# A change to a kernel

A Trainium2 kernel in Tile for eight cores. Each change is traced through the code before it is run; then its result is given, and at the end why.

## The inputs

From the reference program:

~~~python
kernel_name = 'mk_seq_postln_d1_jaxref_r4_b77ff8'
~~~

The reference program's inputs, by name, type and shape, before any split over the cores:

~~~text
L0_attn_x: bfloat16 [4, 1024, 256]
L0_attn_W_in: bfloat16 [256, 1160]
L0_attn_conv_w: bfloat16 [640, 4]
L0_attn_conv_b: bfloat16 [640]
L0_attn_dt_bias: bfloat16 [8]
L0_attn_A_log: bfloat16 [8]
L0_attn_D: bfloat16 [8]
L0_attn_norm_w: bfloat16 [512]
L0_attn_W_out: bfloat16 [512, 256]
L0_ffn_sg: bfloat16 [704, 256]
L0_ffn_su: bfloat16 [704, 256]
L0_ffn_sd: bfloat16 [256, 704]
L0_ffn_rg: bfloat16 [7, 704, 256]
L0_ffn_ru: bfloat16 [7, 704, 256]
L0_ffn_rd: bfloat16 [7, 256, 704]
L0_ffn_wr: bfloat16 [7, 256]
L0_ffn_rb: bfloat16 [7]
~~~

## The kernel

This version passes the check below. Parts that the changes do not touch are left out, as marked.

~~~python
import contextlib
import concourse.bass as bass
import concourse.tile as tile
from concourse import mybir
from concourse.dve_ops import TENSOR_MUL_SAT
from concourse.replica_groups import PhysicalAddress, get_dma_mask_from_physical, logical_to_physical_core_id
F32 = mybir.dt.float32
BF = mybir.dt.bfloat16
I32 = mybir.dt.int32
U32 = mybir.dt.uint32
ACT = mybir.ActivationFunctionType
ALU = mybir.AluOpType
GROUPS = [list(range(8))]
def input_shard_spec():
    return {}
def kernel(tc, ins, outs):
    nc = tc.nc
    V, S, G, T, SP = nc.vector, nc.scalar, nc.gpsimd, nc.tensor, nc.sync
    out = outs[0]
    x_d = ins["L0_attn_x"][:, :, :].flatten_outer_dims()
    with tc.sbuf_pool(name="glob", bufs=1) as gp, tc.psum_pool(name="ps", bufs=1) as pp, contextlib.ExitStack() as stack:
        mstack = contextlib.ExitStack()
# ... lines 23 to 25 left out
        def mm_ps(shape=(128, 512), dt=F32, name="mm"):
            return pp.tile(list(shape), dt, name=name, tag="mm", bufs=4)
        def tp_ps(shape=(128, 512), dt=BF, name="tp"):
            return pp.tile(list(shape), dt, name=name, tag="tp", bufs=2)
        def d_ps(shape=(128, 1024), dt=F32, name="dps"):
            return pp.tile(list(shape), dt, name=name, tag="d", bufs=1)
        epst = gp.tile([128, 1], F32, name="epst")
        def rsq(dst, src, scale=1.0):
            t = wp.tile([128, 1], F32, name="rsqt")
            S.activation(out=t[:], in_=src, func=ACT.Ln, bias=epst[:], scale=scale)
            S.activation(out=dst[:], in_=t[:], func=ACT.Exp, scale=-0.5)
        ET = mybir.EngineType
        stack.enter_context(contextlib.nullcontext())
        ordered = contextlib.ExitStack()
        ordered.enter_context(tc.manual_schedule(engines={ET.PE, ET.Activation, ET.DVE, ET.Pool}))
        idb = gp.tile([128, 128], BF, name="idb")
        G.memset(idb[:], 1.0)
        G.affine_select(out=idb[:], in_=idb[:], pattern=[[-1, 128]], base=0, channel_multiplier=1, compare_op=ALU.is_equal, fill=0.0)
        cbr = cp.tile([128, 640], BF, name="cbr")
        V.memset(cbr[:], 0.0)
        S.preload_act_table_set("natural_log_exp_and_others")
        pid_sp = SP.partition_id()
        cw = cp.tile([128, 5, 4], BF, name="cw")
        S.dma_start(out=cw[:], in_=ins["L0_attn_conv_w"][:, :].rearrange("(t p) k -> p t k", p=128))
        W = bp.tile([128, 2, 1160], BF, name="W")
        Win = ins["L0_attn_W_in"][:, :].rearrange("(k p) n -> p k n", p=128)
        S.dma_start(out=W[:, :, 512:1160], in_=Win[:, :, 512:1160])
        dtb8 = cp.tile([128, 8], BF, name="dtb8")
        S.dma_start(out=dtb8[:], in_=ins["L0_attn_dt_bias"][:].partition_broadcast(128))
        xt = bp.tile([128, 4, 256], BF, name="xt")
        SP.dma_start(out=xt[:], in_=x_d[bass.ds(pid_sp * 512, 512), :].rearrange("(c p) d -> p c d", p=128))
        hal = cp.tile([3, 256], BF, name="hal")
        hb = (pid_sp // 2) * 1024 + (pid_sp % 2) * 509
        SP.dma_start(out=hal[:], in_=x_d[bass.ds(hb, 3), :])
        pidi = cp.tile([128, 1], U32, name="pidi")
        SP.dma_start(out=pidi[:], in_=nc.partition_id_tensor[:, :].partition_broadcast(128))
        alog = cp.tile([128, 8], BF, name="alog")
        SP.dma_start(out=alog[:], in_=ins["L0_attn_A_log"][:].partition_broadcast(128))
        SP.dma_start(out=cbr[0:1, :], in_=ins["L0_attn_conv_b"][:].unsqueeze(0))
        D8 = cp.tile([128, 8], BF, name="D8")
        SP.dma_start(out=D8[:], in_=ins["L0_attn_D"][:].partition_broadcast(128))
        egu = [gp.tile([128, 8, 1408], BF, name=f"egu{k}") for k in range(2)]
        edn = gp.tile([128, 8, 1536], BF, name="edn")
        hall = gp.tile([128, 8, 256], BF, name="hall")
        SP.dma_start(out=W[:, :, 0:512], in_=Win[:, :, 0:512])
        nas = [bp.tile([128, 2, 1536], BF, name=f"na{i}") for i in range(3)]
# ... lines 72 to 74 left out
        shared = [ins[k] for k in ("L0_ffn_sg", "L0_ffn_su", "L0_ffn_sd")]
        def own_load(i, a, dst, part):
            if i == 2:
                SP.dma_start(out=dst.rearrange("p (k i) -> p k i", k=2)[:, :, 0:704], in_=a.rearrange("(k p) i -> p k i", p=128))
            elif part == 0:
                SP.dma_start(out=dst.rearrange("p (t h) -> p t h", t=6)[:, 0:5, :], in_=a[0:640, :].rearrange("(t p) h -> p t h", p=128))
            else:
                SP.dma_start(out=dst.rearrange("p (t h) -> p t h", t=6)[0:64, 5, :], in_=a[640:704, :])
        order = [(0, 0), (1, 0), (0, 1), (1, 1), (2, 0)]
        for i, part in order:
# ... lines 85 to 87 left out
        ga, ua = (nas[i][:, 0, :].rearrange("p (t h) -> p t h", t=6) for i in range(2))
        da = nas[2][:, 0, :].rearrange("p (k i) -> p k i", k=2)
        Wo = bp.tile([128, 4, 256], BF, name="Wo")
        SP.dma_start(out=Wo[:], in_=ins["L0_attn_W_out"][:, :].rearrange("(k p) n -> p k n", p=128))
        nw = cp.tile([128, 4], BF, name="nw")
        SP.dma_start(out=nw[:], in_=ins["L0_attn_norm_w"][:].rearrange("(k p) -> p k", p=128))
        V.memset(epst[:], 1e-5)
        mhalf = gp.tile([128, 1], F32, name="mhalf")
        V.memset(mhalf[:], -0.5)
        onesb = gp.tile([128, 128], BF, name="onesb")
        V.memset(onesb[:], 1.0)
        rb8 = gp.tile([128, 8], BF, name="rb8")
        V.memset(rb8[:], -1e30)
        SP.dma_start(out=rb8[:, 0:7], in_=ins["L0_ffn_rb"][:].partition_broadcast(128))
        wr = gp.tile([128, 256], BF, name="wr")
        V.memset(wr[:], 0.0)
        SP.dma_start(out=wr[0:7, :], in_=ins["L0_ffn_wr"][:, :])
        pio = cp.tile([128, 1], I32, name="pio")
        G.iota(pio[:], pattern=[[0, 1]], base=0, channel_multiplier=1)
        iof = gp.tile([128, 8], F32, name="iof")
        G.iota(iof[:], pattern=[[1, 8]], base=0, channel_multiplier=0, allow_small_or_imprecise_dtypes=True)
        hio3 = cp.tile([128, 8, 128], BF, name="hio")
        hio = hio3[:]
        G.iota(hio, pattern=[[1, 8], [0, 128]], base=0, channel_multiplier=0, allow_small_or_imprecise_dtypes=True)
        mgu = [gp.tile([128, 11, 128], BF, name=f"mgu{k}") for k in range(2)]
        mdn = gp.tile([128, 6, 256], BF, name="mdn")
        G.memset(mdn[64:128, 5, :], 0.0)
        idf = cp.tile([128, 128], F32, name="idf")
        G.tensor_copy(out=idf[:], in_=idb[:])
        e127 = cp.tile([128, 128], F32, name="e127")
        G.memset(e127[:], 1.0)
        G.affine_select(out=e127[:], in_=e127[:], pattern=[[0, 128]], base=-127, channel_multiplier=1, compare_op=ALU.is_equal, fill=0.0)
        maskt = cp.tile([128, 4, 128], BF, name="maskt")
        G.memset(maskt[:], 0.0)
        G.affine_select(out=maskt[:], in_=maskt[:], pattern=[[0, 4], [1, 128]], base=0, channel_multiplier=-1, compare_op=ALU.is_ge, fill=-1e38)
        pb = cp.tile([128, 7], I32, name="pb")
        sh_and = dict(op0=ALU.arith_shift_right, op1=ALU.bitwise_and)
        V.tensor_scalar(out=pb[:, 0:1], in0=pio[:], scalar1=7, scalar2=None, op0=ALU.bitwise_and)
        V.tensor_scalar(out=pb[:, 1:2], in0=pio[:], scalar1=3, scalar2=3, **sh_and)
        V.tensor_scalar(out=pb[:, 2:3], in0=pio[:], scalar1=5, scalar2=None, op0=ALU.arith_shift_right)
        V.tensor_scalar(out=pb[:, 3:4], in0=pio[:], scalar1=3, scalar2=None, op0=ALU.bitwise_and)
        V.tensor_scalar(out=pb[:, 4:5], in0=pio[:], scalar1=3, scalar2=1, **sh_and)
        V.tensor_scalar(out=pb[:, 5:6], in0=pio[:], scalar1=4, scalar2=1, **sh_and)
        V.tensor_scalar(out=pb[:, 6:7], in0=pio[:], scalar1=2, scalar2=1, **sh_and)
        pf = cp.tile([128, 7], F32, name="pf")
        V.tensor_copy(out=pf[:], in_=pb[:])
        mO, m23 = pf[:, 4:5], pf[:, 5:6]
        pinv = cp.tile([128, 2], F32, name="pinv")
        V.tensor_scalar(out=pinv[:], in0=pf[:, 4:6], scalar1=-1.0, scalar2=1.0, op0=ALU.mult, op1=ALU.add)
        mE, m01 = pinv[:, 0:1], pinv[:, 1:2]
        qs = cp.tile([128, 2], F32, name="qs")
        V.scalar_tensor_tensor(out=qs[:, 0:1], in0=pf[:, 2:3], scalar=2.0, in1=pf[:, 6:7], op0=ALU.mult, op1=ALU.add)
        V.scalar_tensor_tensor(out=qs[:, 1:2], in0=pf[:, 1:2], scalar=-100.0, in1=qs[:, 0:1], op0=ALU.mult, op1=ALU.add)
        m4 = cp.tile([128, 4], F32, name="m4")
        chm = cp.tile([128, 4], F32, name="chm")
        chA = cp.tile([128, 4], F32, name="chA")
        chB = cp.tile([128, 4], F32, name="chB")
        V.tensor_scalar(out=m4[:], in0=iof[:, 0:4], scalar1=pf[:, 3:4], scalar2=None, op0=ALU.is_equal)
        V.tensor_scalar(out=chm[:], in0=iof[:, 0:4], scalar1=pf[:, 2:3], scalar2=None, op0=ALU.is_equal)
        V.tensor_scalar(out=chA[:], in0=chm[:], scalar1=m23, scalar2=-1.0, op0=ALU.mult, op1=ALU.mult)
        V.tensor_scalar(out=chB[:], in0=chm[:], scalar1=m01, scalar2=None, op0=ALU.mult)
        d8 = cp.tile([128, 8], F32, name="d8")
        V.tensor_scalar(out=d8[:], in0=iof[:], scalar1=pf[:, 0:1], scalar2=None, op0=ALU.is_equal)
        xT = bp.tile([128, 2, 516], BF, name="xT")
        warm = mm_ps(name="warm")
        for i in range(8):
            T.matmul(warm[:].rearrange("p (a b) -> p a b", a=4), lhsT=idb[:], rhs=idb[:].unsqueeze(1).to_broadcast([128, 4, 128]), start=True, stop=True)
        cwf = cp.tile([128, 5, 4], F32, name="cwf")
        V.tensor_copy(out=cwf[:], in_=cw[:])
        dg = bp.tile([128, 5, 4, 128], BF, name="dg")
        def diag(ts, eng):
            for t in ts:
                for k in range(4):
                    if eng is S:
                        S.activation(out=dg[:, t, k, :], in_=idb[:], func=ACT.Copy, scale=cwf[:, t, k:k + 1])
                    else:
                        eng.tensor_scalar(out=dg[:, t, k, :], in0=idb[:], scalar1=cwf[:, t, k:k + 1], scalar2=None, op0=ALU.mult)
        diag((4, 0), V)
        diag((1, 2), S)
        diag((3,), G)
        Wdt = cp.tile([128, 2, 4, 8], BF, name="Wdt")
        for kt in range(2):
            V.tensor_copy(out=Wdt[:, kt], in_=W[:, kt, 1152:1160].unsqueeze(1).to_broadcast([128, 4, 8]))
        for kt in range(2):
            ps = tp_ps(name="xtp")
            for c in range(4):
                T.transpose(ps[:, c * 128:(c + 1) * 128], xt[:, c, kt * 128:(kt + 1) * 128], idb[:])
            V.tensor_copy(out=xT[:, kt, 3:515], in_=ps[:])
        pdt = mm_ps(shape=(128, 128), name="pdt")
        for c in range(4):
            for kt in range(2):
                T.matmul(pdt[32 * c:32 * c + 32, :], lhsT=Wdt[:, kt].rearrange("p r h -> p (r h)"), rhs=xT[:, kt, 3 + 128 * c:131 + 128 * c], start=(kt == 0), stop=(kt == 1))
        t8 = cp.tile([128, 8], F32, name="t8")
        dtb = cp.tile([128, 1], F32, name="dtb")
        V.tensor_tensor(out=t8[:], in0=d8[:], in1=dtb8[:], op=ALU.mult)
        V.reduce_sum(out=dtb[:], in_=t8[:], axis=mybir.AxisListType.X)
        pidh = cp.tile([128, 1], I32, name="pidh")
        half = cp.tile([128, 1], F32, name="half")
        hm = cp.tile([3, 256], BF, name="hm")
        ph = tp_ps(shape=(128, 2, 4), name="htp")
        V.tensor_scalar(out=pidh[:], in0=pidi[:].bitcast(I32), scalar1=1, scalar2=None, op0=ALU.bitwise_and)
        V.tensor_copy(out=half[:], in_=pidh[:])
        V.tensor_scalar(out=hm[:], in0=hal[:], scalar1=half[0:3, :], scalar2=None, op0=ALU.mult)
        def ct(name, dt=F32):
            return cp.tile([128, 128], dt, name=name)
        Xc = bp.tile([128, 5, 516], BF, name="Xc")
        def inproj_ch(t):
            px = mm_ps(name="pxc")
            for kt in range(2):
                T.matmul(px[:], lhsT=W[:, kt, 512 + 128 * t:640 + 128 * t], rhs=xT[:, kt, 3:515], start=(kt == 0), stop=(kt == 1))
            if t not in (2, 3):
                S.activation(out=Xc[:, t, 3:515], in_=px[:], func=ACT.Copy)
            return px
        av = ct("av")
        S.activation(out=av[:], in_=pdt[:], func=ACT.Abs, bias=dtb[:])
        vp = ct("vp")
        V.tensor_scalar(out=vp[:], in0=pdt[:], scalar1=dtb[:], scalar2=0.0, op0=ALU.add, op1=ALU.max)
        ee = ct("ee")
        S.activation(out=ee[:], in_=av[:], func=ACT.Exp, scale=-1.0)
        lnw = ct("lnw")
        S.activation(out=lnw[:], in_=ee[:], func=ACT.Ln, bias=1.0)
        t8b = cp.tile([128, 8], F32, name="t8b")
        alg = cp.tile([128, 1], F32, name="alg")
        V.tensor_tensor(out=t8b[:], in0=d8[:], in1=alog[:], op=ALU.mult)
        V.reduce_sum(out=alg[:], in_=t8b[:], axis=mybir.AxisListType.X)
        eA = cp.tile([128, 1], F32, name="eA")
        S.activation(out=eA[:], in_=alg[:], func=ACT.Exp)
        inproj_ch(4)
        inproj_ch(0)
        for kt in range(2):
            T.transpose(ph[:, kt, 0:3], hm[:, kt * 128:(kt + 1) * 128], idb[0:3, 0:3])
        V.tensor_copy(out=xT[:, :, 0:3], in_=ph[:, :, 0:3])
        inproj_ch(1)
        phx = tp_ps(shape=(128, 5, 4), dt=F32, name="phx")
        for t in range(5):
            for kt in range(2):
                T.matmul(phx[:, t, 0:3], lhsT=W[:, kt, 512 + 128 * t:640 + 128 * t], rhs=xT[:, kt, 0:3], start=(kt == 0), stop=(kt == 1))
        pxc2 = inproj_ch(2)
        pxc3 = inproj_ch(3)
        ue = ct("ue")
        V.tensor_scalar(out=ue[:], in0=ee[:], scalar1=-0.5, scalar2=1.0, op0=ALU.mult, op1=ALU.add)
        V.tensor_mul(out=ue[:], in0=ue[:], in1=ee[:])
        V.tensor_max(out=ue[:], in0=ue[:], in1=lnw[:])
        dt = ct("dt")
        V.tensor_add(out=dt[:], in0=ue[:], in1=vp[:])
        cum = ct("cum")
        V.tensor_tensor_scan(out=cum[:], data0=dt[:], data1=vp[:], initial=0.0, op0=ALU.add, op1=ALU.max)
        negA = cp.tile([128, 1], F32, name="negA")
        V.tensor_scalar(out=negA[:], in0=eA[:], scalar1=-1.0, scalar2=None, op0=ALU.mult)
        cend = cp.tile([128, 1], F32, name="cend")
        V.tensor_scalar(out=cend[:], in0=cum[:, 127:128], scalar1=negA[:], scalar2=None, op0=ALU.mult)
        ec = ct("ec")
        S.activation(out=ec[:], in_=cum[:], func=ACT.Exp, scale=negA[:])
        dec = ct("dec")
        S.activation(out=dec[:], in_=cum[:], func=ACT.Exp, scale=eA[:], bias=cend[:])
        S.preload_act_table_set("silu_and_others")
        V.tensor_copy(out=Xc[:, :, 0:3], in_=phx[:, :, 0:3])
        V.tensor_copy(out=Xc[:, 2, 3:515], in_=pxc2[:])
        V.tensor_copy(out=Xc[:, 3, 3:515], in_=pxc3[:])
        rm = cp.tile([128, 4], F32, name="rm")
        V.tensor_scalar(out=rm[:], in0=iof[:, 0:4], scalar1=pf[:, 1:2], scalar2=None, op0=ALU.is_equal)
        t4 = ct("t4")
        V.tensor_scalar(out=t4[:], in0=dt[:], scalar1=rm[:, 1:2], scalar2=None, op0=ALU.mult)
        V.scalar_tensor_tensor(out=t4[:], in0=ec[:], scalar=rm[:, 0:1], in1=t4[:], op0=ALU.mult, op1=ALU.add)
        V.tensor_mul(out=dec[:], in0=dec[:], in1=dt[:])
        V.scalar_tensor_tensor(out=t4[:], in0=dec[:], scalar=rm[:, 2:3], in1=t4[:], op0=ALU.mult, op1=ALU.add)
        tm = cp.tile([128, 4, 4, 8], F32, name="tm")
        cd = cp.tile([128, 4, 4], F32, name="cd")
        cpd = cp.tile([128, 4, 4], F32, name="cpd")
        def wtrans(dst, blocks, eng):
            ps = mm_ps(shape=(128, 1024), dt=BF, name="wtp")
            off = 0
            np_ = 128
            for (a, n) in blocks:
                kk, mp = a.shape[0], a.shape[1]
                np_ = min(np_, mp)
                T.transpose(ps[0:mp, off:off + n], a, idb[0:kk, 0:kk])
                off += n
            if eng is S:
                S.activation(out=dst, in_=ps[0:np_, 0:off], func=ACT.Copy)
            else:
                V.tensor_copy(out=dst, in_=ps[0:np_, 0:off])
        def wtrans_gu(kt, e0, e1):
            hs = slice(kt * 128, kt * 128 + 128)
            wtrans(mgu[kt][:, 0:8, :].rearrange("p a b -> p (a b)"), [(w[:, j, hs], 128) for j in range(4) for w in (ga, ua)], e0)
            wtrans(mgu[kt][:, 8:11, :].rearrange("p a b -> p (a b)"), [(w[:, 4, hs], 128) for w in (ga, ua)] + [(w[0:64, 5, hs], 64) for w in (ga, ua)], e1)
        def wtrans_dn():
            wtrans(mdn[:, 0:4, :].rearrange("p a b -> p (a b)"), [(da[:, k, i * 128:(i + 1) * 128], 128) for i in range(4) for k in (0, 1)], S)
            wtrans(mdn[:, 4, :], [(da[:, k, 512:640], 128) for k in (0, 1)], V)
            wtrans(mdn[0:64, 5, :], [(da[:, k, 640:704], 128) for k in (0, 1)], V)
        zs = bp.tile([128, 4, 512], BF, name="zs")
        xs = bp.tile([128, 4, 512], BF, name="xs")
        pc4 = bp.tile([128, 4, 4, 128], BF, name="pc4")
        bcs, cT, gsb, bT = pc4[:, 0], pc4[:, 1], pc4[:, 2], pc4[0:64, 3]
        xdt = bp.tile([128, 4, 512], BF, name="xdt")
        xw = bp.tile([128, 4, 512], BF, name="xw")
        hl = bp.tile([128, 4, 256], F32, name="hl")
        hbuf = bp.tile([128, 256], BF, name="hbuf")
        cTs = bp.tile([128, 4, 4, 128], BF, name="cTs")
        Mt = bp.tile([128, 4, 8, 128], BF, name="Mt")
        Ms = [Mt[:, c] for c in range(4)]
        def conv(c, mid=None):
            pbc = tp_ps(shape=(128, 128), dt=F32, name="pbc")
            T.matmul(pbc[:], lhsT=onesb[:], rhs=cbr[:, 512:640], start=True, stop=False)
            for k in range(4):
                T.matmul(pbc[:], lhsT=Xc[:, 4, 128 * c + k:128 * c + k + 128], rhs=dg[:, 4, k, :], start=False, stop=(k == 3))
            px = mm_ps(name="px")
            T.matmul(px[:], lhsT=onesb[:], rhs=cbr[:, 0:512], start=True, stop=False, skip_group_check=True)
            for t in range(4):
                if t == 2 and mid:
                    mid()
                for k in range(4):
                    T.matmul(px[:, 128 * t:128 * t + 128], lhsT=Xc[:, t, 128 * c + k:128 * c + k + 128], rhs=dg[:, t, k, :], start=False, stop=(k == 3), skip_group_check=True)
            S.activation(out=bcs[:, c, :], in_=pbc[:], func=ACT.Silu)
            S.activation(out=xs[:, c, :], in_=px[:], func=ACT.Silu)
        def zproj(c):
            pz = mm_ps(name="pz")
            for kt in range(2):
                T.matmul(pz[:], lhsT=xT[:, kt, 3 + 128 * c:131 + 128 * c], rhs=W[:, kt, 0:512], start=(kt == 0), stop=(kt == 1))
            S.activation(out=zs[:, c, :], in_=pz[:], func=ACT.Silu)
        def decay(c):
            halves = [d_ps()] if c % 2 == 0 else [mm_ps(name="dm0"), mm_ps(name="dm1")]
            for hh in range(2):
                o = halves[0][:, hh * 512:hh * 512 + 512] if c % 2 == 0 else halves[hh][:]
                T.matmul(o, lhsT=lhc[:, c, :], rhs=rhD[:, 4 * hh:4 * hh + 4, :].rearrange("p a b -> p (a b)"), start=True, stop=False)
                T.matmul(o, lhsT=idb[:], rhs=maskt[:].rearrange("p a b -> p (a b)"), start=False, stop=True)
            for i, t in enumerate(halves):
                w = 1024 // len(halves)
                S.activation(out=Ms[c].rearrange("p h t -> p (h t)")[:, i * w:(i + 1) * w], in_=t[:], func=ACT.Exp)
        def mulM(c):
            V.tensor_tensor(out=Ms[c], in0=Ms[c], in1=gsb[:, c, :].unsqueeze(1).to_broadcast([128, 8, 128]), op=ALU.mult)
        def post1(c):
            pb_ = tp_ps(shape=(128, 128), name="bctp")
            T.transpose(pb_[:], bcs[:, c, :], idb[:])
            V.tensor_copy(out=bT[:, c, :], in_=pb_[0:64, :])
            V.tensor_copy(out=cT[0:64, c, :], in_=pb_[64:128, :])
            V.tensor_copy(out=cT[64:128, c, :], in_=pb_[64:128, :])
        def state(c):
            pst = mm_ps(shape=(128, 256), name="pst")
            T.matmul(pst[0:64, :], lhsT=bcs[:, c, 0:64], rhs=xw[:, c, 0:256], start=True, stop=True)
            T.matmul(pst[64:128, :], lhsT=bcs[:, c, 0:64], rhs=xw[:, c, 256:512], start=True, stop=True)
            if c == 0:
                V.tensor_copy(out=hl[:, 1, :], in_=pst[:])
            else:
                hv = wp.tile([128, 256], F32, name="hv")
                V.tensor_tensor(out=hv[:].rearrange("p (h d) -> p h d", h=4), in0=hl[:, c, :].rearrange("p (h d) -> p h d", h=4), in1=cd[:, c, :].unsqueeze(2).to_broadcast([128, 4, 64]), op=ALU.mult)
                V.tensor_tensor(out=(hl[:, c + 1, :] if c < 3 else hbuf[:]), in0=hv[:], in1=pst[:], op=ALU.add)
        def scores(c):
            pg = tp_ps(shape=(128, 128), dt=F32, name="pg")
            T.matmul(pg[:], lhsT=bT[:, c, :], rhs=cT[0:64, c, :], start=True, stop=True)
            V.tensor_copy(out=gsb[:, c, :], in_=pg[:])
        def scaled_c(c):
            pe_ = mm_ps(name="pec")
            T.matmul(pe_[:], lhsT=selE[:, 2 * c:2 * c + 2, :].rearrange("p a b -> p (a b)"), rhs=ecd[:].rearrange("p a b -> p (a b)"), start=True, stop=True)
            V.tensor_tensor(out=cTs[:, c], in0=pe_[:].rearrange("p (h t) -> p h t", h=4), in1=cT[:, c, :].unsqueeze(1).to_broadcast([128, 4, 128]), op=ALU.mult)
        def xwt(c):
            G.tensor_tensor(out=xw[:, c, :].rearrange("p (h d) -> p h d", h=8), in0=xs[:, c, :].rearrange("p (h d) -> p h d", h=8), in1=tm[:, c, 2, :].unsqueeze(2).to_broadcast([128, 8, 64]), op=ALU.mult)
        hcs = xT[:].rearrange("p k n -> p (k n)")[:, 0:1024].rearrange("p (c n) -> p c n", c=4)
        def hstart(c):
            if c == 0:
                V.tensor_scalar(out=hcs[:, 0, :], in0=hall[:, bass.ds((pid_v // 2) * 2, 1), :].squeeze(1), scalar1=half[:], scalar2=None, op0=ALU.mult)
                return
            hv2 = wp.tile([128, 256], F32, name="hv")
            eng = V if c == 1 else G
            eng.tensor_tensor(out=hv2[:].rearrange("p (h d) -> p h d", h=4), in0=hcs[:, 0, :].rearrange("p (h d) -> p h d", h=4), in1=cpd[:, c, :].unsqueeze(2).to_broadcast([128, 4, 64]), op=ALU.mult)
            eng.tensor_tensor(out=hcs[:, c, :], in0=hv2[:], in1=hl[:, c, :], op=ALU.add)
        def wt1():
            wtrans_gu(1, S, S)
            return cc.remote_dma_broadcast_einops(egu[1][:], mgu[1][:].rearrange("p a b -> p (a b)"), remote_sem=cc.sems[1], **bc)
        def wt2():
            return cc.remote_dma_broadcast_einops(edn[:], mdn[:].rearrange("p a b -> p (a b)"), remote_sem=cc.sems[2], **bc)
        ecd = cp.tile([128, 4, 128], BF, name="ecd")
        selE = cp.tile([128, 8, 64], BF, name="selE")
        delta = cp.tile([128, 8, 128], BF, name="delta")
        rhD = delta
        lhc = cp.tile([128, 4, 128], BF, name="lhc")
        hi, lo, pc, vr = (ct(n, BF) for n in ("hi", "lo", "pc", "vr"))
        dd_ = cp.tile([128, 8, 128], BF, name="ddiag")
        nwf = cp.tile([128, 4], F32, name="nwf")
# ... lines 367 to 372 left out
        def xdtt(c):
            G.tensor_tensor(out=xdt[:, c, :].rearrange("p (h d) -> p h d", h=8), in0=xs[:, c, :].rearrange("p (h d) -> p h d", h=8), in1=tm[:, c, 1, :].unsqueeze(2).to_broadcast([128, 8, 64]), op=ALU.mult)
        def tmT():
            ptm = mm_ps(shape=(128, 128), name="ptm")
            T.transpose(ptm[:], t4[:], idf[:])
            V.tensor_copy(out=tm[:].rearrange("p c r h -> p (c r h)"), in_=ptm[:])
# ... lines 379 to 381 left out
        V.tensor_scalar(out=hi[:], in0=cum[:], scalar1=negA[:], scalar2=None, op0=ALU.mult)
        V.scalar_tensor_tensor(out=lo[:], in0=cum[:], scalar=negA[:], in1=hi[:], op0=ALU.mult, op1=ALU.subtract)
        V.tensor_scalar(out=pc[:], in0=hi[:], scalar1=mE, scalar2=None, op0=ALU.mult)
        V.scalar_tensor_tensor(out=pc[:], in0=lo[:], scalar=mO, in1=pc[:], op0=ALU.mult, op1=ALU.add)
        V.tensor_scalar(out=vr[:], in0=pc[:], scalar1=m01, scalar2=m23, op0=ALU.mult, op1=ALU.add)
        V.tensor_tensor(out=rhD[:], in0=delta[:], in1=vr[:].unsqueeze(1).to_broadcast([128, 8, 128]), op=ALU.mult)
        xwt(1)
        for h in range(4):
            S.activation(out=ecd[:, h, :], in_=ec[:], func=ACT.Copy, scale=m4[:, h:h + 1])
        conv(2)
        pcd = mm_ps(shape=(128, 32), name="pcd")
        T.matmul(pcd[:].rearrange("p (c h) -> p c h", c=4), lhsT=e127[:], rhs=tm[:, :, 0, :], start=True, stop=True)
        pcd3 = pcd[:].rearrange("p (c h) -> p c h", c=4)
        V.tensor_copy(out=cd[0:64], in_=pcd3[0:64, :, 0:4])
        V.tensor_copy(out=cd[64:128], in_=pcd3[64:128, :, 4:8])
# ... lines 397 to 399 left out
        V.tensor_copy(out=cpd[:, 1, :], in_=cd[:, 0, :])
        V.tensor_mul(out=cpd[:, 2, :], in0=cpd[:, 1, :], in1=cd[:, 1, :])
        V.tensor_mul(out=cpd[:, 3, :], in0=cpd[:, 2, :], in1=cd[:, 2, :])
        V.tensor_scalar(out=selE[:], in0=hio[:, :, 0:64], scalar1=qs[:, 1:2], scalar2=None, op0=ALU.is_equal)
# ... lines 404 to 426 left out
        tri = gp.tile([128, 128], BF, name="tri")
        G.memset(tri[:], 1.0)
        G.affine_select(out=tri[:], in_=tri[:], pattern=[[1, 128]], base=0, channel_multiplier=-1, compare_op=ALU.is_gt, fill=0.0)
        z8 = gp.tile([128, 8], F32, name="z8")
        G.memset(z8[:], 0.0)
        io16 = gp.tile([128, 1024], mybir.dt.float16, name="io16")
        G.iota(io16[:], pattern=[[1, 1024]], base=0, channel_multiplier=0, allow_small_or_imprecise_dtypes=True)
        decay(0)
        scores(0)
# ... lines 436 to 454 left out
        x1f = gp.tile([128, 4, 256], F32, name="x1f")
        x1b = gp.tile([128, 4, 256], BF, name="x1b")
        x1l = W[:].rearrange("p k n -> p (k n)")[:, 1024:2048].rearrange("p (c n) -> p c n", c=4)
        x1T = gp.tile([128, 2, 512], BF, name="x1T")
# ... lines 459 to 463 left out
        def y_a(c):
            pt = None
            if c % 2 == 1:
                pt = d_ps(shape=(128, 2, 512), name="py")
                ptv = [pt[:, hh, 0:256] for hh in range(2)]
            else:
                ptv = [mm_ps(shape=(128, 256), name=f"pyh{hh}")[:] for hh in range(2)]
            for hh in range(2):
                for n, (l, r) in enumerate(((dd_, xs), (Ms[c], xdt))):
                    for h4 in range(4):
                        h = 4 * hh + h4
                        T.matmul(ptv[hh][:, h4 * 64:h4 * 64 + 64], lhsT=l[:, h, :], rhs=r[:, c, h * 64:h * 64 + 64], start=(n == 0 and h4 == 0), stop=False, skip_group_check=True)
            for h4 in range(4):
                for hh in range(2):
                    T.matmul(ptv[hh][:, h4 * 64:h4 * 64 + 64], lhsT=cTs[64 * hh:64 * hh + 64, c, h4, :], rhs=hcs[64 * hh:64 * hh + 64, c, h4 * 64:h4 * 64 + 64], start=False, stop=True, skip_group_check=True)
            pys[c] = (pt, ptv)
        def y_z(c):
            pt, ptv = pys[c]
            yz = yzs[c] = wp.tile([128, 512], BF, name="yz")
            if c % 2 == 1:
                V.tensor_tensor(out=yz[:].rearrange("p (a b) -> p a b", a=2), in0=pt[:, :, 0:256], in1=zs[:, c, :].rearrange("p (a b) -> p a b", a=2), op=ALU.mult)
            else:
                for hh in range(2):
                    V.tensor_tensor(out=yz[:, hh * 256:hh * 256 + 256], in0=ptv[hh], in1=zs[:, c, hh * 256:hh * 256 + 256], op=ALU.mult)
        def y_b(c):
            yz = yzs[c]
            ss = wp.tile([128, 1], F32, name="ss")
            sq = wp.tile([128, 512], BF, name="sq", bufs=1)
            pyt = tp_ps(shape=(128, 4, 128), name="pyt")
            for k in range(4):
                T.transpose(pyt[:, k, :], yz[:, k * 128:(k + 1) * 128], idb[:])
            yT = yTs[c] = wp.tile([128, 4, 128], BF, name="yT")
            S.activation(out=sq[:], in_=yz[:], func=ACT.Square, scale=512.0 ** -0.5, accum_out=ss[:])
            S.activation(out=yT[:], in_=pyt[:], func=ACT.Copy)
            rss[c] = wp.tile([128, 1], F32, name="rs")
            t = wp.tile([128, 1], F32, name="rst")
            G.tensor_scalar(out=t[:], in0=ss[:], scalar1=1e-5, scalar2=None, op0=ALU.add)
            G.tensor_tensor(out=rss[c][:], in0=t[:], in1=mhalf[:], op=ALU.pow)
        def y_c(c):
            po = mm_ps(shape=(128, 256), name="po")
            for k in range(4):
                T.matmul(po[:], lhsT=yTs[c][:, k, :], rhs=Wos[:, k, :], start=(k == 0), stop=(k == 3))
            r1 = x1f[:, c, :]
            V.scalar_tensor_tensor(out=r1, in0=po[:], scalar=rss[c][:], in1=xt[:, c, :], op0=ALU.mult, op1=ALU.add)
            bs = wp.tile([128, 6], F32, name="bs", bufs=4)
            V.bn_stats(out=bs[:], in_=r1)
            mv = wp.tile([128, 2], F32, name="mv", bufs=4)
            V.bn_aggr(out=mv[:], in_=bs[:])
            rstd = wp.tile([128, 1], F32, name="rstd", bufs=4)
            return r1, mv, rstd
        def y_r(r1, mv, rstd):
            rsq(rstd, mv[:, 1:2])
        def y_d(c, r1, mv, rstd):
            V.tensor_scalar(out=x1f[:, c, :], in0=r1, scalar1=mv[:, 0:1], scalar2=rstd[:], op0=ALU.subtract, op1=ALU.mult)
            eng = G if c < 3 else V
            eng.tensor_copy(out=x1b[:, c, :], in_=x1f[:, c, :])
            eng.tensor_tensor(out=x1l[:, c, :], in0=x1f[:, c, :], in1=x1b[:, c, :], op=ALU.subtract)
        def y_e(c):
            ps = tp_ps(shape=(128, 4, 128), name="x1tp")
            for n, src in enumerate((x1b, x1l)):
                for kt in range(2):
                    T.transpose(ps[:, 2 * n + kt, :], src[:, c, kt * 128:(kt + 1) * 128], idb[:])
            for n, dst in enumerate((x1T, x1lT)):
                if c < 3:
                    S.activation(out=dst[:, :, c * 128:(c + 1) * 128], in_=ps[:, 2 * n:2 * n + 2, :], func=ACT.Copy)
                else:
                    V.tensor_copy(out=dst[:, :, c * 128:(c + 1) * 128], in_=ps[:, 2 * n:2 * n + 2, :])
        wrT = gp.tile([128, 2, 8], BF, name="wrT")
        def wr_t():
            ps = tp_ps(shape=(128, 2, 128), name="wrtp")
            for kt in range(2):
                T.transpose(ps[:, kt, :], wr[:, kt * 128:(kt + 1) * 128], idb[:])
            V.tensor_copy(out=wrT[:], in_=ps[:, :, 0:8])
        lg = gp.tile([128, 4, 8], F32, name="lg")
        mx = gp.tile([128, 4, 8], F32, name="mx")
        mi = gp.tile([128, 4, 8], U32, name="mi")
        def top2(c):
            pl = tp_ps(shape=(128, 8), dt=F32, name="pl")
            for n, src in enumerate((x1T, x1lT)):
                for kt in range(2):
                    T.matmul(pl[:], lhsT=src[:, kt, c * 128:(c + 1) * 128], rhs=wrT[:, kt, :], start=(n == 0 and kt == 0), stop=(n == 1 and kt == 1))
            V.tensor_tensor(out=lg[:, c, :], in0=pl[:], in1=rb8[:], op=ALU.add)
            V.max(out=mx[:, c, :], in_=lg[:, c, :])
            V.max_index(out=mi[:, c, :], in_max=mx[:, c, :], in_values=lg[:, c, :])
        def fill(n):
            wf = mm_ps(name="fill")
            for _ in range(n):
                T.matmul(wf[:].rearrange("p (a b) -> p a b", a=4), lhsT=idb[:], rhs=idb[:].unsqueeze(1).to_broadcast([128, 4, 128]), start=True, stop=True)
        y_a(0)
        mulM(2)
        y_z(0)
        y_a(1)
        y_z(1)
        y_b(0)
        y_a(2)
        mulM(3)
        y_z(2)
        y_b(1)
        ln0 = y_c(0)
        y_a(3)
        y_z(3)
        y_b(2)
        y_r(*ln0)
        ln1 = y_c(1)
        y_b(3)
        y_d(0, *ln0)
        ln2 = y_c(2)
        y_r(*ln1)
        wtrans_dn()
        ln3 = y_c(3)
        y_r(*ln2)
        y_d(1, *ln1)
        wr_t()
        n1 = wt2()
        y_d(2, *ln2)
        y_r(*ln3)
        y_e(0)
        fill(3)
        y_d(3, *ln3)
        y_e(1)
        fill(2)
        y_e(2)
        S.preload_act_table_set("silu_and_others")
        top2(0)
        y_e(3)
        top2(1)
        top2(3)
        top2(2)
        mstack.close()
        ep = stack.enter_context(tc.sbuf_pool(name="moe", bufs=1))
        wp = stack.enter_context(tc.sbuf_pool(name="work2", bufs=2))
        cc.wait_inc(cc.sems[0], n0, acquire=[egu[0][:]])
        cc.wait_inc(cc.sems[1], n4, acquire=[egu[1][:]])
        hTe = [ep.tile([128, 6, 512], BF, name=f"hTe{i}") for i in range(2)]
        for i in range(2):
            G.memset(hTe[i][64:128, 5, :], 0.0)
        ys = [[ep.tile([128, 512], BF, name=f"ys{i}{kt}") for kt in range(2)] for i in range(2)]
        for i in range(2):
            for kt in range(2):
                G.memset(ys[i][kt][:], 0.0)
        oall = ep.tile([128, 8, 1024], BF, name="oall")
        G.memset(oall[:].rearrange("p a b -> p (a b)").bitcast(F32), 0.0)
        cc.wait_inc(cc.sems[2], n1, acquire=[edn[:]])
        cstack.close()
        cc = stack.enter_context(tc.collective(replica_groups=GROUPS, shared_outs=[oall[:]], sems=4))
        so_ = cc.sems
        cc.wait_entry_barrier(synchronizes=[oall[:]])
        gu = [[egu[k][:, e, :].rearrange("p (a b) -> p a b", a=11) for k in range(2)] for e in range(8)]
        dn = [edn[:, e, :].rearrange("p (a b) -> p a b", a=6) for e in range(8)]
        hT = ep.tile([128, 6, 512], BF, name="hT")
        wg = gu[7]
        Xe = ep.tile([128, 7, 2, 512], BF, name="Xe")
        Pes = {}
        def shared_gu(j):
            pgt = mm_ps(name="pgt")
            for kt in range(2):
                T.matmul(pgt[:], lhsT=wg[kt][:, 2 * j, :], rhs=x1T[:, kt, :], start=(kt == 0), stop=(kt == 1))
            sg = wp.tile([128, 512], BF, name="sgs")
            if j < 5:
                put = mm_ps(name="put")
                for kt in range(2):
                    T.matmul(put[:], lhsT=wg[kt][:, 2 * j + 1, :], rhs=x1T[:, kt, :], start=(kt == 0), stop=(kt == 1))
                S.activation(out=sg[:], in_=pgt[:], func=ACT.Silu)
                return lambda: V.tensor_tensor(out=hT[:, j, :], in0=sg[:], in1=put[:], op=ALU.mult)
            S.activation(out=sg[0:64, :], in_=pgt[0:64, :], func=ACT.Silu)
            return lambda: V.tensor_tensor(out=hT[0:64, 5, :], in0=sg[0:64, :], in1=pgt[64:128, :], op=ALU.mult)
        def counts(e):
            eng_ = V
            r = nc.values_load(cI[0:1, e:e + 1], engines=[ET.PE, ET.Activation, ET.DVE] + ([ET.Pool] if eng_ is G else []), min_val=1, max_val=512, skip_runtime_bounds_check_because="a token count of 512 rows, floored at one")
            for eng in (T, S, V) + ((G,) if eng_ is G else ()):
                eng.move_shape([eng.shape_register(e)], [[(1, r)]])
            Pe = Pes[e] = wp.tile([128, 4, 512], BF, name="Pe", bufs=3)
            rv = eng_.shape_register(e)
            for c in range(4):
                eng_.tensor_scalar(out=Pe[:, c, :].shape_from_register(rv), in0=io16[:, 0:512].shape_from_register(rv), scalar1=rke[:, c, e:e + 1], scalar2=None, op0=ALU.is_equal)
        def gather(e, kts=(0, 1)):
            Pe, rt, rs_ = Pes[e], T.shape_register(e), S.shape_register(e)
            for kt in kts:
                px = tp_ps(dt=F32, name="px")
                for c in range(4):
                    T.matmul(px[:].shape_from_register(rt), lhsT=x1b[:, c, kt * 128:(kt + 1) * 128], rhs=Pe[:, c, :].shape_from_register(rt), start=(c == 0), stop=(c == 3))
                S.activation(out=Xe[:, e, kt, :].shape_from_register(rs_), in_=px[:].shape_from_register(rs_), func=ACT.Copy)
        B48 = [128, 4, 8]
        mif = ep.tile([128, 4, 2], F32, name="mif")
        V.tensor_copy(out=mif[:], in_=mi[:, :, 0:2])
        ohs = []
        for k in range(2):
            oh = ep.tile([128, 4, 8], F32, name=f"oh{k}")
            V.tensor_tensor(out=oh[:], in0=iof[:].unsqueeze(1).to_broadcast(B48), in1=mif[:, :, k:k + 1].to_broadcast(B48), op=ALU.is_equal)
            ohs.append(oh)
        mb = ep.tile([128, 4, 8], BF, name="mb")
        V.tensor_tensor(out=mb[:], in0=ohs[0][:], in1=ohs[1][:], op=ALU.add)
        h0 = shared_gu(0)
        pr = tp_ps(shape=(128, 5, 8), dt=F32, name="pr")
        for c in range(5):
            srcs = [(onesb, k) for k in range(min(c, 4))] + ([(tri, c)] if c < 4 else [])
            for n, (l, k) in enumerate(srcs):
                T.matmul(pr[:, c, :], lhsT=l[:], rhs=mb[:, k, :], start=(n == 0), stop=(n == len(srcs) - 1))
        rk = ep.tile([128, 5, 8], F32, name="rk")
        V.tensor_copy(out=rk[:], in_=pr[:])
        cI = ep.tile([1, 8], I32, name="cI")
        cO = ep.tile([1, 8], I32, name="cO")
        V.tensor_scalar(out=cI[:], in0=rk[0:1, 4, :], scalar1=1.0, scalar2=None, op0=ALU.max)
        rke = ep.tile([128, 4, 8], F32, name="rke")
        V.scalar_tensor_tensor(out=rke[:], in0=rk[:, 0:4, :], scalar=1.0, in1=mb[:], op0=ALU.add, op1=ALU.mult)
        V.tensor_scalar(out=rke[:], in0=rke[:], scalar1=-1.0, scalar2=None, op0=ALU.add)
# ... lines 670 to 673 left out
        incl = ep.tile([128, 8], F32, name="incl")
        V.tensor_tensor_scan(out=incl[:], data0=rk[:, 4, :], data1=z8[:], initial=0.0, op0=ALU.add, op1=ALU.add)
        offs = ep.tile([128, 8], F32, name="offs")
        V.tensor_tensor(out=offs[:], in0=incl[:], in1=rk[:, 4, :], op=ALU.subtract)
        V.tensor_copy(out=cO[:], in_=offs[0:1, :])
# ... lines 679 to 684 left out
        st = ep.tile([128, 4, 8], F32, name="st")
        th = ep.tile([128, 4], F32, name="th")
        sk = [ep.tile([128, 4, 8], F32, name=f"sk{k}") for k in range(2)]
        slot = [ep.tile([128, 4], F32, name=f"slot{k}") for k in range(2)]
        wk2 = [ep.tile([128, 4], F32, name=f"wk{k}") for k in range(2)]
        Pk = [ep.tile([128, 4, 1024], BF, name=f"P{k}") for k in range(2)]
        PT = ep.tile([128, 8, 512], BF, name="PT")
        def slots():
            V.tensor_tensor(out=st[:], in0=rk[:, 0:4, :], in1=offs[:].unsqueeze(1).to_broadcast(B48), op=ALU.add)
            V.tensor_tensor(out=th[:].unsqueeze(2), in0=mx[:, :, 0:1], in1=mx[:, :, 1:2], op=ALU.subtract)
            S.activation(out=th[:], in_=th[:], func=ACT.Tanh, scale=0.5)
            for k in range(2):
                V.tensor_tensor(out=sk[k][:], in0=st[:], in1=ohs[k][:], op=ALU.mult)
                V.reduce_sum(out=slot[k][:], in_=sk[k][:], axis=mybir.AxisListType.X)
                V.tensor_scalar(out=wk2[k][:], in0=th[:], scalar1=(0.5, -0.5)[k], scalar2=0.5, op0=ALU.mult, op1=ALU.add)
        def onehots(c):
            for k in range(2):
                V.tensor_scalar(out=Pk[k][:, c, :], in0=io16[:], scalar1=slot[k][:, c:c + 1], scalar2=wk2[k][:, c:c + 1], op0=ALU.is_equal, op1=ALU.mult)
            G.tensor_tensor(out=Pk[0][:, c, :], in0=Pk[0][:, c, :], in1=Pk[1][:, c, :], op=ALU.add)
        def combine(c):
            ps = tp_ps(shape=(128, 8, 128), name="ptp")
            for sl in range(8):
                T.transpose(ps[:, sl, :], Pk[0][:, c, sl * 128:sl * 128 + 128], idb[:])
            if c % 2:
                S.activation(out=PT[:, :, c * 128:(c + 1) * 128], in_=ps[:], func=ACT.Copy)
            else:
                V.tensor_copy(out=PT[:, :, c * 128:(c + 1) * 128], in_=ps[:])
        SW = 1536
        YT = [ep.tile([128, SW], BF, name=f"YT{kt}") for kt in range(2)]
        oreg = {}
        def pair(i):
            if i % 3 == 0:
                t = d_ps(name="bgu")
                return t[:, 0:512], t[:, 512:1024]
            return mm_ps(name="bg")[:], mm_ps(name="bu")[:]
        def gate_up(e, j):
            rt, rs_, rv = T.shape_register(e), S.shape_register(e), V.shape_register(e)
# ... lines 722 to 725 left out
            if j < 5:
                for kt in range(2):
                    T.matmul(bu.shape_from_register(rt), lhsT=gu[e][kt][:, 2 * j + 1, :], rhs=Xe[:, e, kt, :].shape_from_register(rt), start=(kt == 0), stop=(kt == 1))
                up, rows = bu, slice(0, 128)
            else:
                up, rows = bg[64:128, :], slice(0, 64)
            sg = wp.tile([128, 512], BF, name="sgd", bufs=3)
            S.activation(out=sg[rows, :].shape_from_register(rs_), in_=bg[rows, :].shape_from_register(rs_), func=ACT.Silu)
            V.custom_op(TENSOR_MUL_SAT, out=h[rows, j, :].shape_from_register(rv), in0=sg[rows, :].shape_from_register(rv), in1=up.shape_from_register(rv), s0=3.0e38, s1=-3.0e38)
        def down(e, kt, eng):
            rt = T.shape_register(e)
            h = hTe[e % 2]
            if kt == 0:
                oreg[e] = nc.values_load(cO[0:1, e:e + 1], engines=[ET.DVE if e > 4 else ET.Pool], min_val=0, max_val=1024, skip_runtime_bounds_check_because="a running sum of 1024 slots")
            yd = tp_ps(dt=F32, name="yd")
            for j in range(6):
                T.matmul(yd[:].shape_from_register(rt), lhsT=dn[e][:, j, kt * 128:(kt + 1) * 128], rhs=h[:, j, :].shape_from_register(rt), start=(j == 0), stop=(j == 5))
            if e == 6:
                return yd
            copy_y(e, kt, eng, yd)
        def place_y(e, kt):
            (V if e > 4 else G).tensor_copy(out=YT[kt][:, bass.ds(oreg[e], 512)], in_=ys[e % 2][kt][:])
        def copy_y(e, kt, eng, yd, place=True):
            rs_, rv = S.shape_register(e), V.shape_register(e)
            yt = ys[e % 2][kt]
            if eng is S:
                S.activation(out=yt[:].shape_from_register(rs_), in_=yd[:].shape_from_register(rs_), func=ACT.Copy)
            else:
                V.tensor_copy(out=yt[:].shape_from_register(rv), in_=yd[:].shape_from_register(rv))
            if place:
                place_y(e, kt)
        Ys = ep.tile([128, 8, 256], BF, name="Ys")
        accs = [None] * 4
        def shared_down(c):
            accs[c] = mm_ps(shape=(128, 256), name="acc")
            for j in range(6):
                kk = 128 if j < 5 else 64
                T.matmul(accs[c][:], lhsT=hT[0:kk, j, c * 128:(c + 1) * 128], rhs=dn[7][0:kk, j, :], start=(j == 0), stop=False)
        def part(c, half):
            for sl in range(4 * half, 4 * half + 4):
                T.matmul(accs[c][:], lhsT=PT[:, sl, c * 128:(c + 1) * 128], rhs=Ys[:, sl, :], start=False, stop=(sl == 7))
        def unslot(half, engs, later=False):
            if half == 0:
                dd = d_ps(shape=(128, 2, 2, 2, 256), dt=BF, name="ytp")
                pss = [dd[:, 0, 0], dd[:, 1, 0]]
            else:
                pss = [d_ps(shape=(128, 2, 256), dt=BF, name="ytp1")[:], tp_ps(shape=(128, 2, 256), dt=BF, name="ytp2")[:]]
            for q in range(2):
                for s2 in range(2):
# ... lines 775 to 777 left out
            def copies():
                for q, eng in enumerate(engs):
                    o = Ys[:, 4 * half + 2 * q:4 * half + 2 * q + 2, :]
                    if eng is S:
                        S.activation(out=o, in_=pss[q], func=ACT.Copy)
                    else:
                        V.tensor_copy(out=o, in_=pss[q])
            if later:
                return copies
            copies()
        slots()
# ... lines 789 to 807 left out
        shared_down(0)
        ucopy = unslot(0, (V, V), True)
        yd0 = down(6, 0, S)
        yd1 = down(6, 1, V)
        copy_y(6, 0, S, yd0, False)
        copy_y(6, 1, V, yd1, False)
        S.preload_act_table_set("natural_log_exp_and_others")
        place_y(6, 0)
# ... lines 816 to 819 left out
        part(0, 0)
        def to_rank0(slots_, src, sem, dst):
            for arm in tc.SwitchCoreId([ET.Pool, ET.SP], n=128):
                rank = arm.logical % 8
                phys = [logical_to_physical_core_id(arm.logical - rank + r) for r in range(8)]
                masks = [get_dma_mask_from_physical(p, phys[0]) for p in phys]
                if rank:
                    pa = PhysicalAddress.from_phys(phys[0])
                    cc.remote_dma(slots_[:, rank, :], src, remote_sem=sem, pid=pa.pnc, routing_id=pa.rid, dma_engine_mask=masks[rank])
                else:
                    cc.wait_inc(sem, sum(bin(m).count("1") for m in masks[1:]), acquire=[slots_])
                    SP.dma_start(out=dst, in_=slots_)
        ov = oall[:].rearrange("p r f -> p (r f)").rearrange("p (c r d) -> p c r d", c=4, r=8)
        def scatter(c):
# ... lines 834 to 839 left out
            r2 = wp.tile([128, 256], F32, name="r2")
            V.tensor_tensor(out=r2[:], in0=acc[:], in1=x1f[:, c, :], op=ALU.add)
            bs = wp.tile([128, 6], F32, name="bs")
            V.bn_stats(out=bs[:], in_=r2[:])
            mv = wp.tile([128, 2], F32, name="mv")
            V.bn_aggr(out=mv[:], in_=bs[:])
            rstd = wp.tile([128, 1], F32, name="rstd")
            rsq(rstd, mv[:, 1:2])
            return r2, mv, rstd
        def finish(c, r2, mv, rstd):
            V.tensor_scalar(out=ov[:, c, 0], in0=r2[:], scalar1=mv[:, 0:1], scalar2=rstd[:], op0=ALU.subtract, op1=ALU.mult)
            dst = out[:, :, :].flatten_outer_dims().rearrange("(r c p) d -> c p r d", r=8, p=128)[c]
            to_rank0(ov[:, c], ov[:, c, 0], so_[c], dst)
# ... lines 853 to 860 left out
~~~

## The check

Each version is built for the chip and then run in the instruction-level simulator with its race detector on. The run must end, and the outputs must be finite and agree with the reference within bounds. A version can fail by a data race, a semaphore race, a deadlock, NaN or inf, wrong values, a read of memory that it has not written, or a refusal by the build. The simulator fills memory that was never written with NaN and refuses most reads of bytes that still belong to an earlier tile. Tile gives a tile its slot at its first write; tiles of one tag take their slots in the order in which the code first writes them, while other ready work may be reordered; a deadlock over slots is found when the kernel is built. The race detector takes semaphore waits and drains, with what follows from them, as order. Queue order serves between TensorE's matmuls and transposes, except in the row-tile case below; on another engine it does not order a compute instruction's write after an earlier compute instruction's read, whatever the distance. It also counts as data races, when nothing orders them, two engines on one PSUM bank and 32-partition quadrant, reads included; two matmuls from different row tiles of one tiling mode into one bank and quadrant; and two Pool instructions in which different Q7 cores both read or both write the same 16 partitions, the cores being counted from each operand's start partition. A wait on an engine's compute instruction covers its earlier compute instructions. Most reads of SBUF or PSUM bytes last written under another tensor's name are refused, padding included.

## Change 1, to the kernel above

~~~diff
--- before.py
+++ after.py
@@ -254,7 +254,7 @@
         tm = cp.tile([128, 4, 4, 8], F32, name="tm")
         cd = cp.tile([128, 4, 4], F32, name="cd")
         cpd = cp.tile([128, 4, 4], F32, name="cpd")
-        def wtrans(dst, blocks, eng):
+        def wtrans(dst, blocks, eng, later=False):
             ps = mm_ps(shape=(128, 1024), dt=BF, name="wtp")
             off = 0
             np_ = 128
@@ -263,10 +263,14 @@
                 np_ = min(np_, mp)
                 T.transpose(ps[0:mp, off:off + n], a, idb[0:kk, 0:kk])
                 off += n
-            if eng is S:
-                S.activation(out=dst, in_=ps[0:np_, 0:off], func=ACT.Copy)
-            else:
-                V.tensor_copy(out=dst, in_=ps[0:np_, 0:off])
+            def copy():
+                if eng is S:
+                    S.activation(out=dst, in_=ps[0:np_, 0:off], func=ACT.Copy)
+                else:
+                    V.tensor_copy(out=dst, in_=ps[0:np_, 0:off])
+            if later:
+                return copy
+            copy()
         def wtrans_gu(kt, e0, e1):
             hs = slice(kt * 128, kt * 128 + 128)
             wtrans(mgu[kt][:, 0:8, :].rearrange("p a b -> p (a b)"), [(w[:, j, hs], 128) for j in range(4) for w in (ga, ua)], e0)
@@ -274,7 +278,7 @@
         def wtrans_dn():
             wtrans(mdn[:, 0:4, :].rearrange("p a b -> p (a b)"), [(da[:, k, i * 128:(i + 1) * 128], 128) for i in range(4) for k in (0, 1)], S)
             wtrans(mdn[:, 4, :], [(da[:, k, 512:640], 128) for k in (0, 1)], V)
-            wtrans(mdn[0:64, 5, :], [(da[:, k, 640:704], 128) for k in (0, 1)], V)
+            return wtrans(mdn[0:64, 5, :], [(da[:, k, 640:704], 128) for k in (0, 1)], V, True)
         zs = bp.tile([128, 4, 512], BF, name="zs")
         xs = bp.tile([128, 4, 512], BF, name="xs")
         pc4 = bp.tile([128, 4, 4, 128], BF, name="pc4")
@@ -505,6 +509,8 @@
                 T.matmul(po[:], lhsT=yTs[c][:, k, :], rhs=Wos[:, k, :], start=(k == 0), stop=(k == 3))
             r1 = x1f[:, c, :]
             V.scalar_tensor_tensor(out=r1, in0=po[:], scalar=rss[c][:], in1=xt[:, c, :], op0=ALU.mult, op1=ALU.add)
+            if c == 3:
+                y_d(2, *ln2)
             bs = wp.tile([128, 6], F32, name="bs", bufs=4)
             V.bn_stats(out=bs[:], in_=r1)
             mv = wp.tile([128, 2], F32, name="mv", bufs=4)
@@ -524,7 +530,7 @@
                 for kt in range(2):
                     T.transpose(ps[:, 2 * n + kt, :], src[:, c, kt * 128:(kt + 1) * 128], idb[:])
             for n, dst in enumerate((x1T, x1lT)):
-                if c < 3:
+                if c < 2:
                     S.activation(out=dst[:, :, c * 128:(c + 1) * 128], in_=ps[:, 2 * n:2 * n + 2, :], func=ACT.Copy)
                 else:
                     V.tensor_copy(out=dst[:, :, c * 128:(c + 1) * 128], in_=ps[:, 2 * n:2 * n + 2, :])
@@ -538,7 +544,7 @@
         mx = gp.tile([128, 4, 8], F32, name="mx")
         mi = gp.tile([128, 4, 8], U32, name="mi")
         def top2(c):
-            pl = tp_ps(shape=(128, 8), dt=F32, name="pl")
+            pl = mm_ps(shape=(128, 8), name="pl")
             for n, src in enumerate((x1T, x1lT)):
                 for kt in range(2):
                     T.matmul(pl[:], lhsT=src[:, kt, c * 128:(c + 1) * 128], rhs=wrT[:, kt, :], start=(n == 0 and kt == 0), stop=(n == 1 and kt == 1))
@@ -546,7 +552,7 @@
             V.max(out=mx[:, c, :], in_=lg[:, c, :])
             V.max_index(out=mi[:, c, :], in_max=mx[:, c, :], in_values=lg[:, c, :])
         def fill(n):
-            wf = mm_ps(name="fill")
+            wf = d_ps(shape=(128, 512), name="fill")
             for _ in range(n):
                 T.matmul(wf[:].rearrange("p (a b) -> p a b", a=4), lhsT=idb[:], rhs=idb[:].unsqueeze(1).to_broadcast([128, 4, 128]), start=True, stop=True)
         y_a(0)
@@ -569,26 +575,27 @@
         y_d(0, *ln0)
         ln2 = y_c(2)
         y_r(*ln1)
-        wtrans_dn()
+        y_d(1, *ln1)
         ln3 = y_c(3)
         y_r(*ln2)
-        y_d(1, *ln1)
+        mid = wtrans_dn()
         wr_t()
-        n1 = wt2()
-        y_d(2, *ln2)
+        y_e(0)
         y_r(*ln3)
-        y_e(0)
+        mid()
         fill(3)
-        y_d(3, *ln3)
         y_e(1)
         fill(2)
+        y_d(3, *ln3)
         y_e(2)
+        top2(0)
         S.preload_act_table_set("silu_and_others")
-        top2(0)
         y_e(3)
+        n1 = wt2()
+        fill(2)
         top2(1)
+        top2(2)
         top2(3)
-        top2(2)
         mstack.close()
         ep = stack.enter_context(tc.sbuf_pool(name="moe", bufs=1))
         wp = stack.enter_context(tc.sbuf_pool(name="work2", bufs=2))
~~~

### Trace

1. The hunks in order.
 - `wtrans` gains `later`. It can return its PSUM-to-SBUF copy as a closure (tag mm, 4 slots).
 - `wtrans_dn` returns the closure for its third block, which writes `mdn[0:64, 5, :]`.
 - `y_c` calls `y_d(2, *ln2)` when `c == 3`, between the residual add and `bn_stats`. It touches x1f, x1b, x1l, and the mv and rstd tiles of chunk 2.
 - `y_e` sends chunk 2's copies to VectorE instead of ScalarE.
 - `top2` takes `pl` from tag mm instead of tp.
 - `fill` takes its bank from tag d instead of mm.
 - The call list is reordered: y_d(1), wtrans_dn, mid, y_e, y_d(3), top2, wt2, and the table preload.

2. `wtrans` closure. Does it capture the right values? Each call has its own `dst`, `ps`, `np_`, `off` and `eng`, and the closure runs after the loop has finished. For the third block mp = 64, so np_ = 64 and off = 256. The copy is `ps[0:64, 0:256]` into `mdn[0:64, 5, :]`, 64 by 256, as before. The other callers leave `later=False`, so `copy()` runs at once.

3. Is mdn complete before it is sent? `mid()` is issued before `fill(3)`, and `n1 = wt2()` comes after `y_e(3)`. The source `mdn[:]` therefore has recorded writes from the first two copies, from `mid`, and from the memset of `mdn[64:128, 5, :]`. Tile derives the waits from those writes. `n1` is assigned before `cc.wait_inc(cc.sems[2], n1, ...)`.

4. Name lookup in `y_c`. `ln2` is a local of the kernel function and is captured by the nested function. It is bound by `ln2 = y_c(2)` before `ln3 = y_c(3)` runs. For c = 0, 1, 2 the branch is not taken. `y_d` is defined before any call. So Python raises nothing there.

5. Operands of `y_d(2, *ln2)`. The tuple is (r1, mv, rstd) of chunk 2. The instruction is `V.tensor_scalar(out=x1f[:, c, :], in0=r1, scalar1=mv[:, 0:1], scalar2=rstd[:], ...)`.
 - r1 is `x1f[:, 2, :]`, written by `V.scalar_tensor_tensor` in y_c(2).
 - mv is written by `V.bn_aggr` in y_c(2).
 - rstd is created in y_c(2) by `wp.tile([128, 1], F32, name="rstd", bufs=4)` and is not written there. `y_c` just returns it.

 Its one writer is `y_r`, through `rsq(rstd, mv[:, 1:2])`, whose second ScalarE activation is `S.activation(out=dst[:], ..., func=ACT.Exp, scale=-0.5)`.

6. Where does y_r(*ln2) stand? The new list from chunk 0 on is: `y_r(*ln0)`, `ln1 = y_c(1)`, `y_b(3)`, `y_d(0, *ln0)`, `ln2 = y_c(2)`, `y_r(*ln1)`, `y_d(1, *ln1)`, `ln3 = y_c(3)`, `y_r(*ln2)`.
 - Chunk 0: y_r then y_d. The read follows the write.
 - Chunk 1: y_r(*ln1) then y_d(1). The read follows the write.
 - Chunk 2: y_d(2) is emitted inside `y_c(3)`, and `y_r(*ln2)` is emitted only after `y_c(3)` returns. The read comes before the only write.
 - Chunk 3: y_r(*ln3) then y_d(3). The read follows the write.

7. Could dependency tracking or scheduling repair chunk 2? Dependencies are taken from the traced order. At y_d(2) the rstd tile has no earlier writer, so no wait on the Exp can come from it. The later Exp is recorded as a write after that read, so the recorded order is the wrong way round. DVE and Activation are also both under `manual_schedule`, which gives the reorder no room within each engine's own order; across the two engines it is the recorded order that holds the Exp behind the read.

8. Could an older value sit there? The tag rstd has `bufs=4` in wp, and chunks 0 to 3 make four tiles, so chunk 2's tile is not a reuse of an rstd slot. Tile gives a slot at the first write, and this tile has had none. Even if the bytes had held some other tile, the read would be refused as another tile's bytes. Unwritten bytes hold NaN. Chunk 2's x1f, then x1b and x1l, would follow from it.

9. Was it sound before? The old list ran `y_r(*ln2)`, then `y_d(1, *ln1)`, then `wr_t()` and `wt2()`, then `y_d(2, *ln2)`: the write came first. The hunk in `y_c` moved the read above `y_r(*ln2)`, and the call list left `y_r(*ln2)` in place.

 The printed diff also has no second y_d(2): the old call is deleted. So chunk 2 is never normalised with the written rstd.

10. Slots of tag mm. Order of first writes: po(3), three wtp tiles, then pl for 0, 1, 2, 3. po is freed by the residual add. The first wtp is freed by the ScalarE copy, the second by the VectorE copy, and the third by `mid()`. Four slots hold po and the three wtp tiles. The pl tiles follow `mid()`, and each is freed by its VectorE add. No cycle is found.

11. Tag tp, two slots: wrtp, then x1tp for chunks 0, 1, 2, 3. wrtp is freed by the VectorE copy before `mid()`. Chunk 0's is freed by ScalarE copies issued before y_r(*ln3), and chunk 1's by ScalarE copies after it. y_r(*ln3) needs bn_aggr of chunk 3, already earlier on VectorE. Chunks 2 and 3 are freed by VectorE copies. No cycle.

12. Tag d, one slot: py of chunk 3 is freed by y_z(3), long before `fill(3)`. The fill tile is [128, 512] fp32, one bank, inside the two-bank slot, and its matmuls each set `start=True`. It has no reader, so its release follows its matmuls.

13. y_e(2) on VectorE reads PSUM bf16 and writes SBUF, which is legal. `top2(0)` reads x1T and x1lT of chunk 0, copied in y_e(0). `top2(2)` follows y_e(2). The table preload moves past `top2(0)`, which has no ScalarE work, and the last `rsq` precedes it.

14. Weighing. The call-list, PSUM-tag and wt2 moves close in steps 2, 3 and 10 to 13. The finding of steps 5 to 8 holds on every schedule: `scalar2=rstd[:]` for chunk 2 reads a tile whose single write is issued later. The expected report is a read of memory never written, found at that VectorE instruction. A builder refusal of a tile read before its slot exists, or a NaN carried onward, are lesser alternatives for the same fault.

Verdict before the run: it reads memory that it has not written, or goes out of bounds (chance of passing: 3 in 100).

### Result

The version read memory that it had not written, or went out of bounds.

~~~text
concourse.bass_interp.WorkerFailure: Worker process crashed during simulation: 1 (exit code 1), 2 (exit code 1), 3 (exit code 1), 4 (exit code 1), 5 (exit code 1), 6 (exit code 1), 7 (exit code 1), 8 (exit code 1)
Worker 1 raised RuntimeError: Attempt to read data for sbuf tensor rstd_905 (id: 144) accessed memory that's uninitialized
(The other workers' errors are in this exception's `raised`, and on stderr.)
~~~

## Trying a fix

Steps 5 to 8 found this. `rstd_905` is the rstd tile of chunk 2, read by `y_d(2, *ln2)` inside `y_c(3)` before `y_r(*ln2)` writes it. That activation pair must be issued before `ln3 = y_c(3)`; the new place of `y_d(2)` can stay.

~~~diff
--- before.py
+++ after.py
@@ -577,6 +577,6 @@
         y_r(*ln1)
         y_d(1, *ln1)
+        y_r(*ln2)
         ln3 = y_c(3)
-        y_r(*ln2)
         mid = wtrans_dn()
         wr_t()
~~~

`y_r(*ln2)` needs only the mv tile that `y_c(2)` has written, and `y_c(3)` has no ScalarE instruction, so ScalarE keeps its order while the Exp now precedes the read. No tile or slot is added, and the first-write order within each tag stays. What remains is a second fault hidden behind the first, in the moved `wt2`, the tag changes or an alias in left-out lines; steps 10 to 13 make that unlikely. Chance of passing: 90 in 100.

The patched version passed the check.

The run confirms that the patch cures the fault: the Exp now writes chunk 2's tile before `y_d(2, *ln2)` reads it. It adds no order beyond that and gives up no part of the change; the patched version was not run on a chip. Two words are too strong. "must be issued before `ln3 = y_c(3)`": a call inside `y_c(3)`, ahead of `y_d(2, *ln2)`, would serve too. "needs only the mv tile": `rsq` also reads `epst`.

## Why change 1 failed

The deciding rule is that a read needs an earlier write in the traced order: Tile derives its waits from earlier accesses, and a later writer gives the read nothing to wait for. That unwritten memory may as a rule not be read comes from the check's description. In the first kernel `y_d(2, *ln2)` stood after `y_r(*ln2)`, which protected it. By the code a chip would scale chunk 2 by whatever those SBUF bytes held (not run).

The trace in hindsight. The forecast was right. Step 6 decided it by listing the calls in emission order, and step 5 had shown that `rsq` holds the single writer. Recounted, the orders in steps 6 and 9 and the four `rstd` tiles against `bufs=4` hold. The remark in step 7 that `manual_schedule` "gives the reorder no room" rests on no printed definition, but the finding does not need it. The message settles the doubt left in step 14: the build accepted the program and the simulator refused the read. The patched version passed with the tag changes and the new place of `wt2` untouched, which agrees with steps 10 to 13.

To carry over. When a change moves a consumer call into a helper that runs earlier, list for each tile it reads the call that first writes it, and check that this call is still emitted before the consumer's new place. A tile returned by a function may have been created there but not yet written.
